# A change to a kernel

A Trainium2 kernel in raw Bass. Each change is traced through the code before it is run; then its result is given, and at the end why.

## The inputs

From the reference program:

~~~python
kernel_name = 'mk_seq_postln_d1_jaxref_r8_97cdf3'
_drawn_inputs = setup_inputs
def setup_inputs(seed: int=0):
    np.random.seed(seed)
    _w = jnp.asarray
    def _L0_attn_setup():
        import jax, jax.numpy as jnp
        import numpy as np
        D = 128
        B, L = (4, 1024)
        EPS = 1e-06
        key = jax.random.key(seed)
        ks = jax.random.split(key, 5)
        scale = 0.02
        X = jax.random.normal(ks[0], (B, L, D), dtype=jnp.float32)
        Wq = jax.random.normal(ks[1], (D, D), dtype=jnp.float32) * scale
        Wk = jax.random.normal(ks[2], (D, D), dtype=jnp.float32) * scale
        Wv = jax.random.normal(ks[3], (D, D), dtype=jnp.float32) * scale
        Wc = jax.random.normal(ks[4], (D, D), dtype=jnp.float32) * scale
        return {'X': X, 'Wq': Wq, 'Wk': Wk, 'Wv': Wv, 'Wc': Wc}
    _L0_attn_in = _L0_attn_setup()
    def _L0_ffn_setup():
        import jax, jax.numpy as jnp
        import numpy as np
        B, S, D, F, E, TOP_K = (4, 256, 128, 512, 8, 2)
        LN_EPS = 1e-05
        key = jax.random.key(seed)
        ks = jax.random.split(key, 4)
        sc = lambda fan_in: 1.0 / np.sqrt(fan_in)
        return {'x': jax.random.normal(ks[0], (B, S, D), jnp.float32), 'W1': jax.random.normal(ks[1], (E, D, F), jnp.float32) * sc(D), 'b1': jnp.zeros((E, F), jnp.float32), 'W2': jax.random.normal(ks[2], (E, F, D), jnp.float32) * sc(F), 'b2': jnp.zeros((E, D), jnp.float32), 'Wr': jax.random.normal(ks[3], (D, E), jnp.float32) * sc(D), 'br': jnp.zeros((E,), jnp.float32), 'gamma': jnp.ones((D,), jnp.float32), 'beta': jnp.zeros((D,), jnp.float32)}
    _L0_ffn_in = _L0_ffn_setup()
    _d = {'L0_attn_X': _L0_attn_in['X'], 'L0_attn_Wq': _L0_attn_in['Wq'], 'L0_attn_Wk': _L0_attn_in['Wk'], 'L0_attn_Wv': _L0_attn_in['Wv'], 'L0_attn_Wc': _L0_attn_in['Wc'], 'L0_ffn_W1': _L0_ffn_in['W1'], 'L0_ffn_b1': _L0_ffn_in['b1'], 'L0_ffn_W2': _L0_ffn_in['W2'], 'L0_ffn_b2': _L0_ffn_in['b2'], 'L0_ffn_Wr': _L0_ffn_in['Wr'], 'L0_ffn_br': _L0_ffn_in['br'], 'L0_ffn_gamma': _L0_ffn_in['gamma'], 'L0_ffn_beta': _L0_ffn_in['beta']}
    _x0 = _d['L0_attn_X']
    _d['L0_attn_X'] = jax.random.normal(jax.random.fold_in(jax.random.key(seed), 1), (8, 256, 128), dtype=_x0.dtype)
    del _x0
    return _d
def setup_inputs(seed=0):
    import zlib
    import numpy as np
    out = dict(_drawn_inputs(seed))
    spreads = {'L0_ffn_b1': (0.0, 0.341),
     'L0_ffn_b2': (0.0, 0.278),
     'L0_ffn_br': (0.0, 0.1),
     'L0_ffn_gamma': (1.0, 0.2),
     'L0_ffn_beta': (0.0, 0.1)}
    factors = {'L0_attn_Wq': 8.0, 'L0_attn_Wk': 8.0, 'L0_attn_Wv': 8.0, 'L0_attn_Wc': 8.0}
    for name, (base, spread) in spreads.items():
        noise = np.random.default_rng([zlib.crc32(name.encode()), seed]).standard_normal(out[name].shape)
        drawn = base * np.exp(spread * noise) if base else spread * noise
        out[name] = jnp.asarray(drawn.astype(out[name].dtype))
    for name, factor in factors.items():
        out[name] = (out[name] * factor).astype(out[name].dtype)
    return out
~~~

## The kernel

This version passes the check below. Lines that stand in the diff are not repeated here, as marked.

~~~python
import concourse.bass as bass
from concourse import mybir
from contextlib import ExitStack
F32 = mybir.dt.float32
U32 = mybir.dt.uint32
ALU = mybir.AluOpType
ACT = mybir.ActivationFunctionType
AX = mybir.AxisListType
ATTN_EPS = 1e-6
LN_EPS = 1e-5
TOP_K = 2
def attention_free_moe_block(nc, xt_d, x_d, wkvqc_d, w1b_d, w2_d, b2_d, wr_d, rows_d, ident_d, out_d):
    B, S, D = x_d.shape
    E = w1b_d.shape[0]
    NF = w2_d.shape[2] // D
    F = NF * D
# ... lines 17 to 23 stand in the diff
            return ctx.enter_context(nc.sbuf_tensor(name, shape, dt))
        def psum(name, shape, dt=F32):
            return ctx.enter_context(nc.psum_tensor(name, shape, dt))
        def sem(name):
            return ctx.enter_context(nc.semaphore(name))
        xt = sb("xt", [D, B * S])
        x_tok = sb("x_tok", [128, B * NT, D])
        wkvqc = sb("wkvqc", [D, 4 * D])
        wc_half = sb("wc_half", [D, D])
        wr = sb("wr", [D, E])
        rows = sb("rows", [128, E + 2 * D])
        ident = sb("ident", [128, 128])
        ones = sb("ones", [128, S])
        neg_half = sb("neg_half", [128, NT])
        br_row = rows[:, 0:E]
        gamma_row = rows[:, E:E + D]
        beta_row = rows[:, E + D:E + 2 * D]
# ... lines 41 to 86 stand in the diff
        kvq_ps = [bank[0:3], bank[5:8]]
        attn_ps = bank[3][:, 0:S]
        x1t_ps = bank[4][:, 0:S]
        logit_ps = bank[4][:, S:S + E]
        h_ps = [bank[0:2], bank[5:7]]
        out_ps = [bank[2], bank[7]]
        in_k = sem("in_k")
        in_xt = [sem(f"in_xt{n}") for n in range(G)]
        in_x = sem("in_x")
        in_small = sem("in_small")
        const_ok = sem("const_ok")
        wc_ok = sem("wc_ok")
        k_in_ps = sem("k_in_ps")
        v_in_ps = sem("v_in_ps")
        q_in_ps = sem("q_in_ps")
        k_exp_ok = sem("k_exp_ok")
        v_ok = sem("v_ok")
        q_tanh_ok = sem("q_tanh_ok")
        k_sum_ok = sem("k_sum_ok")
        k_inv_ok = sem("k_inv_ok")
        kv_ok = sem("kv_ok")
        kv_sum_ok = sem("kv_sum_ok")
        kv_gate_ok = sem("kv_gate_ok")
        o_t_ok = sem("o_t_ok")
        attn_in_ps = sem("attn_in_ps")
# ... lines 112 to 117 stand in the diff
        x1_ok = sem("x1_ok")
        x1t_in_ps = sem("x1t_in_ps")
        x1_t_ok = sem("x1_t_ok")
        logit_in_ps = sem("logit_in_ps")
        logits_ok = sem("logits_ok")
        top_ok = sem("top_ok")
        top_i_ok = sem("top_i_ok")
        top_d_ok = sem("top_d_ok")
        th8_ok = sem("th8_ok")
        den8_ok = sem("den8_ok")
        inv8_ok = sem("inv8_ok")
        exp8_ok = sem("exp8_ok")
        sum8_ok = sem("sum8_ok")
        isum8_ok = sem("isum8_ok")
# ... lines 132 to 140 stand in the diff
        b2w_ok = sem("b2w_ok")
        b2c_ok = sem("b2c_ok")
        x1_b2_ok = sem("x1_b2_ok")
        x1_beta_ok = sem("x1_beta_ok")
        y0_ok = sem("y0_ok")
        y_ok = sem("y_ok")
        z_ok = sem("z_ok")
        zg_ok = sem("zg_ok")
        u_ok = sem("u_ok")
        fin_ok = sem("fin_ok")
        out_dma = [sem(f"out_dma{p}") for p in range(2)]
        block = ctx.enter_context(nc.Block())
        @block.sync
# ... lines 154 to 183 stand in the diff
        def _(pe):
            def project(g):
                pe.wait_ge(in_xt[g], 16)
                cols = xt[:, g * GS:(g + 1) * GS]
                if g >= 2:
                    pe.wait_ge(k_exp_ok, g - 1)
                pe.matmul(kvq_ps[g % 2][0][:, :], wkvqc[:, 0:D], cols, start=True, stop=True).then_inc(k_in_ps, 1)
                if g >= 2:
                    pe.wait_ge(v_ok, g - 1)
                pe.matmul(kvq_ps[g % 2][1][:, :], wkvqc[:, D:2 * D], cols, start=True, stop=True).then_inc(v_in_ps, 1)
                if g >= 2:
# ... lines 195 to 274 stand in the diff
            act.dma_start(wr[:, :], wr_d).then_inc(in_small, 16)
            act.dma_start(rows[:, :], rows_d.partition_broadcast(128)).then_inc(in_small, 16)
            act.dma_start(ident[:, :], ident_d).then_inc(in_small, 16)
            act.dma_start(x_tok[:, :, :], x_d.rearrange("b (j t) d -> t (b j) d", t=128)).then_inc(in_x, 16)
            def keys(g):
                cols = slice(g * GS, (g + 1) * GS)
                act.wait_ge(k_in_ps, g + 1)
                nc.scalar.activation(k_exp[:, cols], kvq_ps[g % 2][0][:, :], ACT.Exp).then_inc(k_exp_ok, 1)
                act.wait_ge(v_in_ps, g + 1)
                nc.scalar.copy(v_sb[:, cols], kvq_ps[g % 2][1][:, :]).then_inc(v_ok, 1)
                act.wait_ge(q_in_ps, g + 1)
                nc.scalar.activation(q_tanh[:, cols], kvq_ps[g % 2][2][:, :], ACT.Tanh,
                                     scale=0.5).then_inc(q_tanh_ok, 1)
            def norm(n, src, dst, b, done):
                act.wait_ge(shift_ok[n], b + 1)
                for t in range(NT):
# ... lines 291 to 536 stand in the diff
    from concourse.bass_utils import run_bass_kernel_spmd as _run
    X = _np.asarray(inputs["L0_attn_X"])
    W1, W2 = _np.asarray(inputs["L0_ffn_W1"]), _np.asarray(inputs["L0_ffn_W2"])
    B, S, D = X.shape
    E, _, F = W1.shape
    NF = F // D
    row = lambda *names: [_np.asarray(inputs[n]).reshape(1, -1) for n in names]
    arrays = {
        "xt": X.transpose(2, 0, 1).reshape(D, B * S),
        "x": X,
        "wkvqc": _np.concatenate([_np.asarray(inputs["L0_attn_W" + n]) for n in "kvqc"], axis=1),
        "w1b": _np.concatenate([W1, _np.asarray(inputs["L0_ffn_b1"]).reshape(E, NF, D).transpose(0, 2, 1)], axis=2),
        "w2": W2.reshape(E, NF, D, D).transpose(0, 2, 1, 3).reshape(E, D, NF * D),
        "b2": _np.asarray(inputs["L0_ffn_b2"]),
        "wr": _np.asarray(inputs["L0_ffn_Wr"]),
        "rows": _np.concatenate(row("L0_ffn_br", "L0_ffn_gamma", "L0_ffn_beta"), axis=1),
        "ident": _np.eye(128, dtype=_np.float32),
    }
    arrays = {n: _np.ascontiguousarray(a) for n, a in arrays.items()}
    nc = _bacc.Bacc("TRN2", target_bir_lowering=False, num_devices=1)
    aps = [nc.dram_tensor("in_" + n, a.shape, F32, kind="ExternalInput").ap() for n, a in arrays.items()]
    out = nc.dram_tensor("out", X.shape, F32, kind="ExternalOutput").ap()
    attention_free_moe_block(nc, *aps, out)
    r = _run(nc, [{"in_" + n: a for n, a in arrays.items()}], core_ids=[0])
    return r.results[0]["out"]
~~~

## The check

Each version is built for the chip and then run in the instruction-level simulator with its race detector on. The run must end, and the outputs must be finite and agree with the reference within bounds. A version can fail by a data race, a semaphore race, a deadlock, NaN or inf, wrong values, a read of memory that it has not written, or a refusal by the build. The simulator fills memory that was never written with NaN and refuses most reads of bytes that still belong to an earlier tile.

## Change 1, to the kernel above

~~~diff
--- before.py
+++ after.py
@@ -17,7 +17,8 @@
     NT = S // 128
     GB = 512 // S
     G, GS = B // GB, GB * S
-    AHEAD = 2
+    WARM = 7
+    R = 4
     assert D == 128 and S == 256 and B % 2 == 0 and B >= 4
     with ExitStack() as ctx:
         def sb(name, shape, dt=F32):
@@ -41,46 +42,47 @@
         k_exp = sb("k_exp", [D, B * S])
         v_sb = sb("v_sb", [D, B * S])
         q_tanh = sb("q_tanh", [D, B * S])
-        k_sum = [sb(f"k_sum{p}", [D, S]) for p in range(2)]
-        k_inv = [sb(f"k_inv{p}", [D, S]) for p in range(2)]
-        kv = [sb(f"kv{p}", [D, S]) for p in range(2)]
-        kv_sum = [sb(f"kv_sum{p}", [D, S]) for p in range(2)]
-        kv_gate = [sb(f"kv_gate{p}", [D, S]) for p in range(2)]
-        o_t = [sb(f"o_t{p}", [D, S]) for p in range(2)]
-        res1 = [sb(f"res1_{p}", [128, NT, D]) for p in range(2)]
-        x1 = [sb(f"x1_{p}", [128, NT, D]) for p in range(2)]
-        x1_t = [sb(f"x1_t{p}", [D, S]) for p in range(2)]
-        x1_sum = [sb(f"x1_sum{p}", [D, 1]) for p in range(2)]
-        logits = [sb(f"logits{p}", [128, E]) for p in range(2)]
-        top = [sb(f"top{p}", [128, E]) for p in range(2)]
-        top_i = [sb(f"top_i{p}", [128, E], U32) for p in range(2)]
-        top_d = [sb(f"top_d{p}", [128, E]) for p in range(2)]
-        th8 = [sb(f"th8_{p}", [128, E]) for p in range(2)]
-        den8 = [sb(f"den8_{p}", [128, E]) for p in range(2)]
-        inv8 = [sb(f"inv8_{p}", [128, E]) for p in range(2)]
-        exp8 = [sb(f"exp8_{p}", [128, E]) for p in range(2)]
-        sum8 = [sb(f"sum8_{p}", [128, 1]) for p in range(2)]
-        isum8 = [sb(f"isum8_{p}", [128, 1]) for p in range(2)]
-        dp = [sb(f"dp{p}", [128, 1]) for p in range(2)]
-        th2 = [sb(f"th2_{p}", [128, 1]) for p in range(2)]
-        w_top = [sb(f"w_top{p}", [128, TOP_K]) for p in range(2)]
-        w1b = [sb(f"w1b{s}", [D, F + NF]) for s in range(2 * TOP_K)]
-        w2 = [sb(f"w2_{s}", [128, NF, D]) for s in range(2 * TOP_K)]
-        b2 = [sb(f"b2_{s}", [128, D]) for s in range(2 * TOP_K)]
+        k_sum = [sb(f"k_sum{p}", [D, S]) for p in range(R)]
+        k_inv = [sb(f"k_inv{p}", [D, S]) for p in range(R)]
+        kv = [sb(f"kv{p}", [D, S]) for p in range(R)]
+        kv_sum = [sb(f"kv_sum{p}", [D, S]) for p in range(R)]
+        kv_gate = [sb(f"kv_gate{p}", [D, S]) for p in range(R)]
+        o_t = [sb(f"o_t{p}", [D, S]) for p in range(R)]
+        res1 = [sb(f"res1_{p}", [128, NT, D]) for p in range(R)]
+        x1 = [sb(f"x1_{p}", [128, NT, D]) for p in range(R)]
+        x1_t = [sb(f"x1_t{p}", [D, S]) for p in range(R)]
+        x1_sum = [sb(f"x1_sum{p}", [D, 1]) for p in range(R)]
+        logits = [sb(f"logits{p}", [128, E]) for p in range(R)]
+        top = [sb(f"top{p}", [128, E]) for p in range(R)]
+        top_i = [sb(f"top_i{p}", [128, E], U32) for p in range(R)]
+        top_d = [sb(f"top_d{p}", [128, E]) for p in range(R)]
+        th8 = [sb(f"th8_{p}", [128, E]) for p in range(R)]
+        den8 = [sb(f"den8_{p}", [128, E]) for p in range(R)]
+        inv8 = [sb(f"inv8_{p}", [128, E]) for p in range(R)]
+        exp8 = [sb(f"exp8_{p}", [128, E]) for p in range(R)]
+        sum8 = [sb(f"sum8_{p}", [128, 1]) for p in range(R)]
+        isum8 = [sb(f"isum8_{p}", [128, 1]) for p in range(R)]
+        dp = [sb(f"dp{p}", [128, 1]) for p in range(R)]
+        th2 = [sb(f"th2_{p}", [128, 1]) for p in range(R)]
+        w_top = [sb(f"w_top{p}", [128, TOP_K]) for p in range(R)]
+        w1b = [sb(f"w1b{s}", [D, F + NF]) for s in range(R * TOP_K)]
+        w2 = [sb(f"w2_{s}", [128, NF, D]) for s in range(R * TOP_K)]
+        b2 = [sb(f"b2_{s}", [128, D]) for s in range(R * TOP_K)]
         h_t = [sb(f"h_t{k}", [128, NF, S]) for k in range(TOP_K)]
         b2w = [sb(f"b2w{k}", [128, D]) for k in range(TOP_K)]
         b2c = sb("b2c", [128, D])
-        x1_b2 = [sb(f"x1_b2_{p}", [128, NT, D]) for p in range(2)]
-        x1_beta = [sb(f"x1_beta{p}", [128, NT, D]) for p in range(2)]
+        x1_b2 = [sb(f"x1_b2_{p}", [128, NT, D]) for p in range(R)]
+        x1_beta = [sb(f"x1_beta{p}", [128, NT, D]) for p in range(R)]
         y0 = sb("y0", [128, NT, D])
-        y = sb("y", [128, NT, D])
+        y = [sb(f"y_{p}", [128, NT, D]) for p in range(2)]
         z = sb("z", [128, NT, D])
         zg = sb("zg", [128, NT, D])
-        u = sb("u", [128, NT, D])
+        u = [sb(f"u_{p}", [128, NT, D]) for p in range(2)]
         fin = [sb(f"fin{p}", [128, NT, D]) for p in range(2)]
         stats = [sb(f"stats{n}", [128, NT, 6]) for n in range(3)]
         mv = [sb(f"mv{n}", [128, NT, 2]) for n in range(3)]
         var_eps = [sb(f"var_eps{n}", [128, NT]) for n in range(3)]
+        neg_mean = [sb(f"neg_mean{n}", [128, NT]) for n in range(3)]
         rstd = [sb(f"rstd{n}", [128, NT]) for n in range(3)]
         shift = [sb(f"shift{n}", [128, NT]) for n in range(3)]
         bank = [psum(f"bank{n}", [128, 512]) for n in range(8)]
@@ -112,6 +114,7 @@
         res1_ok = sem("res1_ok")
         stats_ok = [sem(f"stats_ok{n}") for n in range(3)]
         mv_ok = [sem(f"mv_ok{n}") for n in range(3)]
+        neg_mean_ok = [sem(f"neg_mean_ok{n}") for n in range(3)]
         eps_ok = [sem(f"eps_ok{n}") for n in range(3)]
         rstd_ok = [sem(f"rstd_ok{n}") for n in range(3)]
         shift_ok = [sem(f"shift_ok{n}") for n in range(3)]
@@ -132,9 +135,9 @@
         dp_ok = sem("dp_ok")
         th2_ok = sem("th2_ok")
         w_top_ok = sem("w_top_ok")
-        w1_in = [sem(f"w1_in{s}") for s in range(2 * TOP_K)]
-        w2_in = [sem(f"w2_in{s}") for s in range(2 * TOP_K)]
-        b2_in = [sem(f"b2_in{s}") for s in range(2 * TOP_K)]
+        w1_in = [sem(f"w1_in{s}") for s in range(R * TOP_K)]
+        w2_in = [sem(f"w2_in{s}") for s in range(R * TOP_K)]
+        b2_in = [sem(f"b2_in{s}") for s in range(R * TOP_K)]
         h_in_ps = sem("h_in_ps")
         h_ok = sem("h_ok")
         out_in_ps = sem("out_in_ps")
@@ -154,30 +157,30 @@
         def _(sp):
             for g in range(G):
                 sp.dma_start(xt[:, g * GS:(g + 1) * GS], xt_d[:, g * GS:(g + 1) * GS]).then_inc(in_xt[g], 16)
-            def fetch(b, p, i):
+            def fetch(b):
                 sp.wait_ge(top_i_ok, b + 1)
+                if b >= R:
+                    sp.wait_ge(out_in_ps, TOP_K * (b - R + 1))
+                    sp.wait_ge(x1_b2_ok, b - R + 1)
                 for k in range(TOP_K):
-                    s = TOP_K * p + k
-                    e = sp.value_load(top_i[p][0:1, k:k + 1], min_val=0, max_val=E - 1)
-                    if not (isinstance(b, int) and b < 2):
-                        sp.wait_ge(out_in_ps, 2 * b - 3 + k)
-                        sp.wait_ge(x1_b2_ok, b - 1)
+                    s = TOP_K * (b % R) + k
+                    e = sp.value_load(top_i[b % R][0:1, k:k + 1], min_val=0, max_val=E - 1)
                     sp.dma_start(w1b[s][:, :], w1b_d[bass.ds(e, 1), :, :].rearrange("e p n -> (e p) n")
                                  ).then_inc(w1_in[s], 16)
                     sp.dma_start(w2[s][:, :, :].rearrange("p c d -> p (c d)"),
                                  w2_d[bass.ds(e, 1), :, :].rearrange("e p n -> (e p) n")).then_inc(w2_in[s], 16)
                     sp.dma_start(b2[s][:, :], b2_d[bass.ds(e, 1), :].partition_broadcast(128)
                                  .rearrange("p e d -> p (e d)")).then_inc(b2_in[s], 16)
-            def store(b, p):
+            def store(b):
                 sp.wait_ge(fin_ok, b + 1)
-                sp.dma_start(out_d[bass.ds(b, 1), :, :].rearrange("b (j t) d -> t (b j) d", t=128),
-                             fin[p][:, :, :]).then_inc(out_dma[p], 16)
+                sp.dma_start(out_d[b, :, :].rearrange("(j t) d -> t j d", t=128),
+                             fin[b % 2][:, :, :]).then_inc(out_dma[b % 2], 16)
             for b in range(B):
-                fetch(b, b % 2, b // 2)
-                if b >= AHEAD + 1:
-                    store(b - AHEAD - 1, (b - AHEAD - 1) % 2)
-            for b in range(B - AHEAD - 1, B):
-                store(b, b % 2)
+                fetch(b)
+                if b >= 3:
+                    store(b - 3)
+            for b in range(B - 3, B):
+                store(b)
             for p in range(2):
                 sp.wait_ge(out_dma[p], 16 * (B // 2))
         @block.tensor
@@ -195,80 +198,85 @@
                     pe.wait_ge(q_tanh_ok, g - 1)
                 pe.matmul(kvq_ps[g % 2][2][:, :], wkvqc[:, 2 * D:3 * D], cols, start=True,
                           stop=True).then_inc(q_in_ps, 1)
-            def attn_out(b, p):
+            def attn_out(b):
                 pe.wait_ge(o_t_ok, b + 1)
-                if isinstance(b, int) and b == 0:
+                if b == 0:
                     pe.wait_ge(wc_ok, 1)
                 else:
                     pe.wait_ge(res1_ok, b)
                 for t in range(NT):
-                    mm = pe.matmul(attn_ps[:, t * D:(t + 1) * D], o_t[p][:, t * 128:(t + 1) * 128], wc_half[:, :],
+                    mm = pe.matmul(attn_ps[:, t * D:(t + 1) * D], o_t[b % R][:, t * 128:(t + 1) * 128], wc_half[:, :],
                                    start=True, stop=True)
                 mm.then_inc(attn_in_ps, 1)
-            def transpose_x1(b, p):
+            def transpose_x1(b):
                 pe.wait_ge(x1_ok, b + 1)
-                if isinstance(b, int) and b == 0:
+                if b == 0:
                     pe.wait_ge(in_small, 48)
                 else:
                     pe.wait_ge(logits_ok, b)
                 for t in range(NT):
-                    mm = pe.transpose(x1t_ps[:, t * 128:(t + 1) * 128], x1[p][:, t, :], ident[:, :])
+                    mm = pe.transpose(x1t_ps[:, t * 128:(t + 1) * 128], x1[b % R][:, t, :], ident[:, :])
                 mm.then_inc(x1t_in_ps, 1)
-            def router(b, p):
+            def router(b):
                 pe.wait_ge(x1_t_ok, b + 1)
-                pe.matmul(logit_ps, x1_sum[p][:, 0:1].to_broadcast([D, 128]), wr[:, :], start=True,
+                pe.matmul(logit_ps, x1_sum[b % R][:, 0:1].to_broadcast([D, 128]), wr[:, :], start=True,
                           stop=True).then_inc(logit_in_ps, 1)
-            def up(b, p, k, i):
-                s = TOP_K * p + k
-                pe.wait_ge(w1_in[s], 16 * (i + 1))
-                if p == 0 and isinstance(i, int) and i == 0:
+            def up(b, k):
+                s = TOP_K * (b % R) + k
+                pe.wait_ge(w1_in[s], 16 * (b // R + 1))
+                if b == 0:
                     pe.wait_ge(v_ok, G - 1 + k)
+                else:
+                    pe.wait_ge(h_ok, TOP_K * (b - 1) + k + 1)
                 for c in range(NF):
                     mm = pe.matmul(h_ps[k][c // 2][:, (c % 2) * S:(c % 2 + 1) * S], w1b[s][:, c * D:(c + 1) * D],
-                                   x1_t[p][:, :], start=True, stop=True)
+                                   x1_t[b % R][:, :], start=True, stop=True)
                     if c % 2:
                         mm.then_inc(h_in_ps, 1)
-            def down(b, p, k, i):
-                s = TOP_K * p + k
-                q = 2 * b + k
-                pe.wait_ge(w2_in[s], 16 * (i + 1))
-                pe.wait_ge(h_ok, q + 1)
-                if k == 0 and not (isinstance(b, int) and b < 2):
+            def down(b, k):
+                s = TOP_K * (b % R) + k
+                pe.wait_ge(w2_in[s], 16 * (b // R + 1))
+                pe.wait_ge(h_ok, TOP_K * b + k + 1)
+                if k == 0 and b < 2:
+                    pe.wait_ge(q_tanh_ok, G - 1 + b)
+                if k == 0 and b >= 2:
                     pe.wait_ge(y_ok, b - 1)
-                if k == 0 and isinstance(b, int) and b < 2:
-                    pe.wait_ge(q_tanh_ok, G - 1 + b)
                 for t in range(NT):
                     for c in range(NF):
-                        mm = pe.matmul(out_ps[p][:, k * S + t * D:k * S + (t + 1) * D],
+                        mm = pe.matmul(out_ps[b % 2][:, k * S + t * D:k * S + (t + 1) * D],
                                        h_t[k][:, c, t * 128:(t + 1) * 128], w2[s][:, c, :],
                                        start=(c == 0), stop=(c == NF - 1))
                 mm.then_inc(out_in_ps, 1)
+            pe.wait_ge(const_ok, 1)
+            for n in range(WARM):
+                pe.matmul(bank[4][:, 0:S], ones[:, 0:128], ones[:, :], start=True, stop=True)
             pe.wait_ge(in_k, 16)
             project(0)
             project(1)
-            attn_out(0, 0)
+            attn_out(0)
             project(2)
-            transpose_x1(0, 0)
-            attn_out(1, 1)
-            router(0, 0)
+            transpose_x1(0)
+            attn_out(1)
+            router(0)
             project(3)
-            transpose_x1(1, 1)
-            router(1, 1)
-            up(0, 0, 0, 0)
+            transpose_x1(1)
+            router(1)
+            up(0, 0)
+            attn_out(2)
             for b in range(B):
-                p, i = b % 2, b // 2
-                ahead = b + AHEAD < B
-                if ahead:
-                    attn_out(b + AHEAD, p)
-                up(b, p, 1, i)
-                down(b, p, 0, i)
-                if ahead:
-                    transpose_x1(b + AHEAD, p)
+                if 0 < b and b + 2 < B:
+                    transpose_x1(b + 2)
+                up(b, 1)
+                if b == 0:
+                    transpose_x1(b + 2)
+                if b + 2 < B:
+                    router(b + 2)
+                if b + 3 < B:
+                    attn_out(b + 3)
+                down(b, 0)
                 if b + 1 < B:
-                    up(b + 1, 1 - p, 0, (b + 1) // 2)
-                if ahead:
-                    router(b + AHEAD, p)
-                down(b, p, 1, i)
+                    up(b + 1, 0)
+                down(b, 1)
         @block.scalar
         def _(act):
             act.dma_start(wkvqc[:, :], wkvqc_d).then_inc(in_k, 16)
@@ -291,246 +299,333 @@
                     a = nc.scalar.activation(dst[:, t, :], src[:, t, :], ACT.Identity, bias=shift[n][:, t:t + 1],
                                              scale=rstd[n][:, t:t + 1])
                 a.then_inc(done, 1)
-            def norm1(b, p):
-                if not (isinstance(b, int) and b < 2):
-                    act.wait_ge(x1_b2_ok, b - 1)
-                    act.wait_ge(x1_beta_ok, b - 1)
-                norm(0, res1[p], x1[p], b, x1_ok)
-            def evacuate_x1t(b, p):
+            def norm1(b):
+                if b >= R:
+                    act.wait_ge(x1_beta_ok, b - R + 1)
+                norm(0, res1[b % R], x1[b % R], b, x1_ok)
+            def evacuate_x1t(b):
                 act.wait_ge(x1t_in_ps, b + 1)
-                nc.scalar.activation(x1_t[p][:, :], x1t_ps, ACT.Identity,
-                                     accum_out=x1_sum[p][:, :]).then_inc(x1_t_ok, 1)
-            def gelu(b, p, k):
-                q = 2 * b + k
+                nc.scalar.activation(x1_t[b % R][:, :], x1t_ps, ACT.Identity,
+                                     accum_out=x1_sum[b % R][:, :]).then_inc(x1_t_ok, 1)
+            def gelu(b, k):
+                q = TOP_K * b + k
+                if b >= 1:
+                    act.wait_ge(out_in_ps, q - 1)
                 for c in range(NF):
                     if c % 2 == 0:
                         act.wait_ge(h_in_ps, NF // 2 * q + c // 2 + 1)
-                    if c == 0 and not (isinstance(b, int) and b < 1):
-                        act.wait_ge(out_in_ps, q - 1)
                     a = nc.scalar.activation(h_t[k][:, c, :], h_ps[k][c // 2][:, (c % 2) * S:(c % 2 + 1) * S],
-                                             ACT.Gelu, bias=w1b[TOP_K * p + k][:, F + c:F + c + 1])
+                                             ACT.Gelu, bias=w1b[TOP_K * (b % R) + k][:, F + c:F + c + 1])
                 a.then_inc(h_ok, 1)
-            def router_tanh8(b, p):
+            def router_tanh8(b):
                 act.wait_ge(top_d_ok, b + 1)
-                nc.scalar.activation(th8[p][:, :], top_d[p][:, :], ACT.Tanh, scale=0.5).then_inc(th8_ok, 1)
-            def router_tanh2(b, p):
+                nc.scalar.activation(th8[b % R][:, :], top_d[b % R][:, :], ACT.Tanh, scale=0.5).then_inc(th8_ok, 1)
+            def router_tanh2(b):
                 act.wait_ge(dp_ok, b + 1)
-                nc.scalar.activation(th2[p][:, :], dp[p][:, :], ACT.Tanh, scale=0.5).then_inc(th2_ok, 1)
+                nc.scalar.activation(th2[b % R][:, :], dp[b % R][:, :], ACT.Tanh, scale=0.5).then_inc(th2_ok, 1)
             def norm2(b):
-                norm(1, y, z, b, z_ok)
-            def norm3(b, p):
-                if not (isinstance(b, int) and b < 2):
-                    act.wait_ge(out_dma[p], 16 * ((b - p) // 2))
-                norm(2, u, fin[p], b, fin_ok)
+                norm(1, y[b % 2], z, b, z_ok)
+            def norm3(b):
+                if b >= 2:
+                    act.wait_ge(out_dma[b % 2], 16 * (b // 2))
+                norm(2, u[b % 2], fin[b % 2], b, fin_ok)
             keys(0)
             keys(1)
-            norm1(0, 0)
+            norm1(0)
             keys(2)
-            evacuate_x1t(0, 0)
-            norm1(1, 1)
+            evacuate_x1t(0)
+            norm1(1)
             keys(3)
-            evacuate_x1t(1, 1)
-            router_tanh8(0, 0)
-            router_tanh2(0, 0)
-            router_tanh8(1, 1)
-            gelu(0, 0, 0)
+            router_tanh8(0)
+            evacuate_x1t(1)
+            gelu(0, 0)
+            norm1(2)
+            router_tanh8(1)
             for b in range(B + 1):
-                p = b % 2
-                ahead = b + AHEAD < B
+                if 0 < b and b + 2 < B:
+                    evacuate_x1t(b + 2)
                 if b < B:
-                    gelu(b, p, 1)
+                    gelu(b, 1)
+                if b == 0:
+                    evacuate_x1t(b + 2)
+                if b > 0:
+                    norm2(b - 1)
+                if b + 3 < B:
+                    norm1(b + 3)
+                if b < B:
+                    router_tanh2(b)
+                if b + 2 < B:
+                    router_tanh8(b + 2)
                 if b + 1 < B:
-                    router_tanh2(b + 1, 1 - p)
-                if ahead:
-                    norm1(b + AHEAD, p)
-                if b > 0:
-                    norm2(b - 1)
-                if ahead:
-                    evacuate_x1t(b + AHEAD, p)
-                if b + 1 < B:
-                    gelu(b + 1, 1 - p, 0)
-                if b > 0:
-                    norm3(b - 1, 1 - p)
-                if ahead:
-                    router_tanh8(b + AHEAD, p)
+                    gelu(b + 1, 0)
+                if b > 0:
+                    norm3(b - 1)
         @block.vector
         def _(dve):
+            def cols(a, b):
+                return a[:, b * S:(b + 1) * S]
+            def sum_keys(b):
+                dve.wait_ge(k_exp_ok, b // GB + 1)
+                nc.vector.tensor_tensor_scan(k_sum[b % R][:, :], ones[:, :], cols(k_exp, b), ATTN_EPS, ALU.mult,
+                                             ALU.add).then_inc(k_sum_ok, 1)
+            def invert_keys(b):
+                dve.wait_ge(k_sum_ok, b + 1)
+                nc.vector.reciprocal(k_inv[b % R][:, :], k_sum[b % R][:, :]).then_inc(k_inv_ok, 1)
+            def sum_kv(b):
+                dve.wait_ge(kv_ok, b + 1)
+                nc.vector.tensor_tensor_scan(kv_sum[b % R][:, :], ones[:, :], kv[b % R][:, :], 0.0, ALU.mult,
+                                             ALU.add).then_inc(kv_sum_ok, 1)
+            def gate_kv(b):
+                dve.wait_ge(q_tanh_ok, b // GB + 1)
+                dve.wait_ge(kv_sum_ok, b + 1)
+                nc.vector.scalar_tensor_tensor(out=kv_gate[b % R][:, :], in0=cols(q_tanh, b), scalar=1.0,
+                                               in1=kv_sum[b % R][:, :], op0=ALU.add,
+                                               op1=ALU.mult).then_inc(kv_gate_ok, 1)
+            def attend(b):
+                dve.wait_ge(kv_gate_ok, b + 1)
+                dve.wait_ge(k_inv_ok, b + 1)
+                nc.vector.tensor_tensor(o_t[b % R][:, :], kv_gate[b % R][:, :], k_inv[b % R][:, :],
+                                        ALU.mult).then_inc(o_t_ok, 1)
+            def add_x(b):
+                dve.wait_ge(attn_in_ps, b + 1)
+                nc.vector.tensor_tensor(res1[b % R][:, :, :], attn_ps.rearrange("p (j d) -> p j d", d=D),
+                                        x_tok[:, b * NT:(b + 1) * NT, :], ALU.add).then_inc(res1_ok, 1)
+            def tile_stats(n, src, b, ready):
+                dve.wait_ge(ready, b + 1)
+                for t in range(NT):
+                    nc.vector.bn_stats(stats[n][:, t, :], src[:, t, :]).then_inc(stats_ok[n], 1)
+                for t in range(NT):
+                    dve.wait_ge(stats_ok[n], NT * b + t + 1)
+                    nc.vector.bn_aggr(mv[n][:, t, :], stats[n][:, t, :]).then_inc(mv_ok[n], 1)
+            def prepare_norm(n, b):
+                dve.wait_ge(mv_ok[n], NT * (b + 1))
+                nc.vector.tensor_scalar(var_eps[n][:, :], mv[n][:, :, 1], LN_EPS, None, ALU.add).then_inc(eps_ok[n], 1)
+                nc.vector.tensor_scalar(neg_mean[n][:, :], mv[n][:, :, 0], -1.0, None,
+                                        ALU.mult).then_inc(neg_mean_ok[n], 1)
+            def add_br(b):
+                dve.wait_ge(logit_in_ps, b + 1)
+                nc.vector.scalar_tensor_tensor(out=logits[b % R][:, :], in0=logit_ps, scalar=1.0 / S, in1=br_row,
+                                               op0=ALU.mult, op1=ALU.add).then_inc(logits_ok, 1)
+            def sort_logits(b):
+                dve.wait_ge(logits_ok, b + 1)
+                nc.vector.max(top[b % R][:, :], logits[b % R][:, :]).then_inc(top_ok, 1)
+            def find_experts(b):
+                dve.wait_ge(top_ok, b + 1)
+                nc.vector.max_index(top_i[b % R][:, :], top[b % R][:, :], logits[b % R][:, :]).then_inc(top_i_ok, 1)
+            def below_top(b):
+                nc.vector.tensor_scalar(top_d[b % R][:, :], top[b % R][:, :], top[b % R][:, 0:1], None,
+                                        ALU.subtract).then_inc(top_d_ok, 1)
+            def exp_denominator(b):
+                dve.wait_ge(th8_ok, b + 1)
+                nc.vector.tensor_scalar(den8[b % R][:, :], th8[b % R][:, :], -1.0, 1.0, ALU.mult,
+                                        ALU.add).then_inc(den8_ok, 1)
+            def exp_inverse(b):
+                dve.wait_ge(den8_ok, b + 1)
+                nc.vector.reciprocal(inv8[b % R][:, :], den8[b % R][:, :]).then_inc(inv8_ok, 1)
+            def exp_value(b):
+                dve.wait_ge(inv8_ok, b + 1)
+                nc.vector.tensor_scalar(exp8[b % R][:, :], inv8[b % R][:, :], 2.0, -1.0, ALU.mult,
+                                        ALU.add).then_inc(exp8_ok, 1)
+            def exp_sum(b):
+                dve.wait_ge(exp8_ok, b + 1)
+                nc.vector.tensor_reduce(sum8[b % R][:, :], exp8[b % R][:, :], AX.X, ALU.add).then_inc(sum8_ok, 1)
+            def exp_sum_inverse(b):
+                dve.wait_ge(sum8_ok, b + 1)
+                nc.vector.reciprocal(isum8[b % R][:, :], sum8[b % R][:, :]).then_inc(isum8_ok, 1)
+            def top_two_apart(b):
+                dve.wait_ge(isum8_ok, b + 1)
+                nc.vector.scalar_tensor_tensor(out=dp[b % R][:, :], in0=exp8[b % R][:, 0:1],
+                                               scalar=exp8[b % R][:, 1:2], in1=isum8[b % R][:, :],
+                                               op0=ALU.subtract, op1=ALU.mult).then_inc(dp_ok, 1)
+            def top_weights(b):
+                dve.wait_ge(th2_ok, b + 1)
+                nc.vector.tensor_scalar(w_top[b % R][:, 0:1], th2[b % R][:, :], 0.5, 0.5, ALU.mult, ALU.add)
+                nc.vector.tensor_scalar(w_top[b % R][:, 1:2], th2[b % R][:, :], -0.5, 0.5, ALU.mult,
+                                        ALU.add).then_inc(w_top_ok, 1)
+            def combine_first(b):
+                dve.wait_ge(x1_b2_ok, b + 1)
+                dve.wait_ge(out_in_ps, TOP_K * (b + 1))
+                nc.vector.scalar_tensor_tensor(out=y0[:, :, :], in0=expert_out(b, 0), scalar=w_top[b % R][:, 0:1],
+                                               in1=x1_b2[b % R][:, :, :], op0=ALU.mult,
+                                               op1=ALU.add).then_inc(y0_ok, 1)
+            def combine_second(b):
+                dve.wait_ge(y0_ok, b + 1)
+                nc.vector.scalar_tensor_tensor(out=y[b % 2][:, :, :], in0=expert_out(b, 1),
+                                               scalar=w_top[b % R][:, 1:2], in1=y0[:, :, :], op0=ALU.mult,
+                                               op1=ALU.add).then_inc(y_ok, 1)
+            def expert_out(b, k):
+                return out_ps[b % 2][:, k * S:(k + 1) * S].rearrange("p (j d) -> p j d", d=D)
+            def add_x1(b):
+                dve.wait_ge(zg_ok, b + 1)
+                nc.vector.tensor_tensor(u[b % 2][:, :, :], zg[:, :, :], x1_beta[b % R][:, :, :],
+                                        ALU.add).then_inc(u_ok, 1)
             nc.vector.memset(ones[:, :], 1.0).then_inc(const_ok, 1)
             nc.vector.memset(neg_half[:, :], -0.5).then_inc(const_ok, 1)
             dve.wait_ge(in_k, 16)
             nc.vector.tensor_scalar(wc_half[:, :], wkvqc[:, 3 * D:4 * D], 0.5, None, ALU.mult).then_inc(wc_ok, 1)
-            def cols(a, b):
-                return a[:, bass.ds(b * S, S)]
-            def group(b):
-                return min(b // GB, G - 1) if isinstance(b, int) else b // GB
-            def attn_denominator(b, p):
-                dve.wait_ge(k_exp_ok, group(b) + 1)
-                nc.vector.tensor_tensor_scan(k_sum[p][:, :], ones[:, :], cols(k_exp, b), ATTN_EPS, ALU.mult,
-                                             ALU.add).then_inc(k_sum_ok, 1)
-                dve.wait_ge(k_sum_ok, b + 1)
-                nc.vector.reciprocal(k_inv[p][:, :], k_sum[p][:, :]).then_inc(k_inv_ok, 1)
-            def attn_numerator(b, p):
-                dve.wait_ge(v_ok, group(b) + 1)
-                nc.vector.tensor_tensor(kv[p][:, :], cols(k_exp, b), cols(v_sb, b), ALU.mult).then_inc(kv_ok, 1)
-                dve.wait_ge(kv_ok, b + 1)
-                nc.vector.tensor_tensor_scan(kv_sum[p][:, :], ones[:, :], kv[p][:, :], 0.0, ALU.mult,
-                                             ALU.add).then_inc(kv_sum_ok, 1)
-                dve.wait_ge(q_tanh_ok, group(b) + 1)
-                dve.wait_ge(kv_sum_ok, b + 1)
-                nc.vector.scalar_tensor_tensor(out=kv_gate[p][:, :], in0=cols(q_tanh, b), scalar=1.0,
-                                               in1=kv_sum[p][:, :], op0=ALU.add, op1=ALU.mult).then_inc(kv_gate_ok, 1)
-                dve.wait_ge(kv_gate_ok, b + 1)
-                dve.wait_ge(k_inv_ok, b + 1)
-                nc.vector.tensor_tensor(o_t[p][:, :], kv_gate[p][:, :], k_inv[p][:, :],
-                                        ALU.mult).then_inc(o_t_ok, 1)
-            def mean_var(n, src, b):
-                for t in range(NT):
-                    st = nc.vector.bn_stats(stats[n][:, t, :], src[:, t, :])
-                st.then_inc(stats_ok[n], 1)
-                dve.wait_ge(stats_ok[n], b + 1)
-                for t in range(NT):
-                    ag = nc.vector.bn_aggr(mv[n][:, t, :], stats[n][:, t, :])
-                ag.then_inc(mv_ok[n], 1)
-            def ln1(b, p):
-                dve.wait_ge(attn_in_ps, b + 1)
-                if isinstance(b, int) and b == 0:
-                    dve.wait_ge(in_x, 16)
-                nc.vector.tensor_tensor(res1[p][:, :, :], attn_ps.rearrange("p (j d) -> p j d", d=D),
-                                        x_tok[:, bass.ds(b * NT, NT), :], ALU.add).then_inc(res1_ok, 1)
-                dve.wait_ge(res1_ok, b + 1)
-                mean_var(0, res1[p], b)
-            def choose(b, p):
-                dve.wait_ge(logit_in_ps, b + 1)
-                nc.vector.scalar_tensor_tensor(out=logits[p][:, :], in0=logit_ps, scalar=1.0 / S, in1=br_row,
-                                               op0=ALU.mult, op1=ALU.add).then_inc(logits_ok, 1)
-                dve.wait_ge(logits_ok, b + 1)
-                nc.vector.max(top[p][:, :], logits[p][:, :]).then_inc(top_ok, 1)
-                dve.wait_ge(top_ok, b + 1)
-                nc.vector.max_index(top_i[p][:, :], top[p][:, :], logits[p][:, :]).then_inc(top_i_ok, 1)
-                nc.vector.tensor_scalar(top_d[p][:, :], top[p][:, :], top[p][:, 0:1], None,
-                                        ALU.subtract).then_inc(top_d_ok, 1)
-            def soft_max(b, p):
-                dve.wait_ge(th8_ok, b + 1)
-                nc.vector.tensor_scalar(den8[p][:, :], th8[p][:, :], -1.0, 1.0, ALU.mult, ALU.add).then_inc(den8_ok, 1)
-                dve.wait_ge(den8_ok, b + 1)
-                nc.vector.reciprocal(inv8[p][:, :], den8[p][:, :]).then_inc(inv8_ok, 1)
-                dve.wait_ge(inv8_ok, b + 1)
-                nc.vector.tensor_scalar(exp8[p][:, :], inv8[p][:, :], 2.0, -1.0, ALU.mult, ALU.add).then_inc(exp8_ok, 1)
-                dve.wait_ge(exp8_ok, b + 1)
-                nc.vector.tensor_reduce(sum8[p][:, :], exp8[p][:, :], AX.X, ALU.add).then_inc(sum8_ok, 1)
-                dve.wait_ge(sum8_ok, b + 1)
-                nc.vector.reciprocal(isum8[p][:, :], sum8[p][:, :]).then_inc(isum8_ok, 1)
-                dve.wait_ge(isum8_ok, b + 1)
-                nc.vector.scalar_tensor_tensor(out=dp[p][:, :], in0=exp8[p][:, 0:1], scalar=exp8[p][:, 1:2],
-                                               in1=isum8[p][:, :], op0=ALU.subtract, op1=ALU.mult).then_inc(dp_ok, 1)
-            def weights(b, p):
-                dve.wait_ge(th2_ok, b + 1)
-                nc.vector.tensor_scalar(w_top[p][:, 0:1], th2[p][:, :], 0.5, 0.5, ALU.mult, ALU.add)
-                nc.vector.tensor_scalar(w_top[p][:, 1:2], th2[p][:, :], -0.5, 0.5, ALU.mult,
-                                        ALU.add).then_inc(w_top_ok, 1)
-            def combine(b, p):
-                v = out_ps[p][:, :].rearrange("p (k j d) -> p k j d", k=TOP_K, d=D)
-                dve.wait_ge(x1_b2_ok, b + 1)
-                dve.wait_ge(out_in_ps, 2 * b + 2)
-                nc.vector.scalar_tensor_tensor(out=y0[:, :, :], in0=v[:, 0], scalar=w_top[p][:, 0:1],
-                                               in1=x1_b2[p][:, :, :], op0=ALU.mult, op1=ALU.add).then_inc(y0_ok, 1)
-                dve.wait_ge(y0_ok, b + 1)
-                nc.vector.scalar_tensor_tensor(out=y[:, :, :], in0=v[:, 1], scalar=w_top[p][:, 1:2],
-                                               in1=y0[:, :, :], op0=ALU.mult, op1=ALU.add).then_inc(y_ok, 1)
-                dve.wait_ge(y_ok, b + 1)
-                mean_var(1, y, b)
-            def residual(b, p):
-                dve.wait_ge(zg_ok, b + 1)
-                nc.vector.tensor_tensor(u[:, :, :], zg[:, :, :], x1_beta[p][:, :, :], ALU.add).then_inc(u_ok, 1)
-                dve.wait_ge(u_ok, b + 1)
-                mean_var(2, u, b)
             dve.wait_ge(const_ok, 2)
-            attn_denominator(0, 0)
-            attn_numerator(0, 0)
-            attn_denominator(1, 1)
+            sum_keys(0)
+            invert_keys(0)
+            sum_kv(0)
+            sum_keys(1)
+            gate_kv(0)
+            attend(0)
+            dve.wait_ge(in_x, 16)
             dve.wait_ge(in_small, 48)
-            ln1(0, 0)
-            attn_numerator(1, 1)
-            ln1(1, 1)
-            choose(0, 0)
-            attn_denominator(2, 0)
-            soft_max(0, 0)
-            attn_numerator(2, 0)
-            weights(0, 0)
-            choose(1, 1)
+            invert_keys(1)
+            add_x(0)
+            sum_kv(1)
+            tile_stats(0, res1[0], 0, res1_ok)
+            prepare_norm(0, 0)
+            gate_kv(1)
+            attend(1)
+            sum_keys(2)
+            invert_keys(2)
+            add_x(1)
+            sum_kv(2)
+            tile_stats(0, res1[1], 1, res1_ok)
+            prepare_norm(0, 1)
+            gate_kv(2)
+            add_br(0)
+            sort_logits(0)
+            attend(2)
+            find_experts(0)
+            below_top(0)
+            sum_keys(3)
+            add_x(2)
+            sum_kv(3)
+            tile_stats(0, res1[2], 2, res1_ok)
+            prepare_norm(0, 2)
+            add_br(1)
+            gate_kv(3)
+            sort_logits(1)
+            exp_denominator(0)
+            find_experts(1)
+            below_top(1)
+            exp_inverse(0)
+            invert_keys(3)
+            exp_value(0)
+            attend(3)
+            exp_sum(0)
             for b in range(B + 1):
-                p = b % 2
-                ahead = b + AHEAD < B
+                last, now, soon, attn, far = b - 1, b, b + 2, b + 3, b + 4
+                if b > 0:
+                    combine_first(last)
+                if now < B:
+                    exp_sum_inverse(now)
+                if b > 0:
+                    combine_second(last)
+                if now < B:
+                    top_two_apart(now)
+                if b > 0:
+                    tile_stats(1, y[last % 2], last, y_ok)
+                if far < B:
+                    sum_keys(far)
+                if b > 0:
+                    prepare_norm(1, last)
+                if soon < B:
+                    add_br(soon)
+                if far < B:
+                    invert_keys(far)
+                if soon < B:
+                    sort_logits(soon)
+                if attn < B:
+                    add_x(attn)
+                if soon < B:
+                    find_experts(soon)
+                    below_top(soon)
+                if attn < B:
+                    tile_stats(0, res1[attn % R], attn, res1_ok)
+                if now < B:
+                    top_weights(now)
+                if attn < B:
+                    prepare_norm(0, attn)
+                if far < B:
+                    sum_kv(far)
                 if b + 1 < B:
-                    soft_max(b + 1, 1 - p)
-                if ahead:
-                    ln1(b + AHEAD, p)
-                if b > 0:
-                    combine(b - 1, 1 - p)
-                if b + AHEAD + 1 < B:
-                    attn_denominator(b + AHEAD + 1, 1 - p)
+                    exp_denominator(b + 1)
+                if b > 0:
+                    add_x1(last)
                 if b + 1 < B:
-                    weights(b + 1, 1 - p)
-                if b > 0:
-                    residual(b - 1, 1 - p)
-                if b + AHEAD + 1 < B:
-                    attn_numerator(b + AHEAD + 1, 1 - p)
-                if ahead:
-                    choose(b + AHEAD, p)
+                    exp_inverse(b + 1)
+                if far < B:
+                    gate_kv(far)
+                if b > 0:
+                    tile_stats(2, u[last % 2], last, u_ok)
+                if b + 1 < B:
+                    exp_value(b + 1)
+                if far < B:
+                    attend(far)
+                if b > 0:
+                    prepare_norm(2, last)
+                if b + 1 < B:
+                    exp_sum(b + 1)
         @block.gpsimd
         def _(pool):
+            def k_times_v(b):
+                pool.wait_ge(k_exp_ok, b // GB + 1)
+                pool.wait_ge(v_ok, b // GB + 1)
+                if b >= R:
+                    pool.wait_ge(kv_sum_ok, b - R + 1)
+                nc.gpsimd.tensor_tensor(kv[b % R][:, :], k_exp[:, b * S:(b + 1) * S], v_sb[:, b * S:(b + 1) * S],
+                                        ALU.mult).then_inc(kv_ok, 1)
             def rsqrt(n, b):
-                pool.wait_ge(mv_ok[n], b + 1)
-                nc.gpsimd.tensor_scalar(var_eps[n][:, :], mv[n][:, :, 1], LN_EPS, None, ALU.add).then_inc(eps_ok[n], 1)
                 pool.wait_ge(eps_ok[n], b + 1)
                 nc.gpsimd.tensor_tensor(rstd[n][:, :], var_eps[n][:, :], neg_half[:, :], ALU.pow).then_inc(rstd_ok[n], 1)
+                pool.wait_ge(neg_mean_ok[n], b + 1)
                 pool.wait_ge(rstd_ok[n], b + 1)
-                for t in range(NT):
-                    s = nc.gpsimd.tensor_scalar(shift[n][:, t:t + 1], mv[n][:, t, 0:1], rstd[n][:, t:t + 1], -1.0,
-                                                ALU.mult, ALU.mult)
-                s.then_inc(shift_ok[n], 1)
-            def bias_terms(b, p, i):
+                nc.gpsimd.tensor_tensor(shift[n][:, :], neg_mean[n][:, :], rstd[n][:, :],
+                                        ALU.mult).then_inc(shift_ok[n], 1)
+            def weigh_b2(b):
                 pool.wait_ge(w_top_ok, b + 1)
                 for k in range(TOP_K):
-                    s = TOP_K * p + k
-                    pool.wait_ge(b2_in[s], 16 * (i + 1))
-                    m = nc.gpsimd.tensor_scalar(b2w[k][:, :], b2[s][:, :], w_top[p][:, k:k + 1], 1.0, ALU.mult,
+                    s = TOP_K * (b % R) + k
+                    pool.wait_ge(b2_in[s], 16 * (b // R + 1))
+                    m = nc.gpsimd.tensor_scalar(b2w[k][:, :], b2[s][:, :], w_top[b % R][:, k:k + 1], 1.0, ALU.mult,
                                                 ALU.mult)
                 m.then_inc(b2w_ok, 1)
                 pool.wait_ge(b2w_ok, b + 1)
                 nc.gpsimd.tensor_tensor(b2c[:, :], b2w[0][:, :], b2w[1][:, :], ALU.add).then_inc(b2c_ok, 1)
+            def add_b2(b):
                 pool.wait_ge(b2c_ok, b + 1)
                 pool.wait_ge(x1_ok, b + 1)
-                if not (isinstance(b, int) and b < 2):
-                    pool.wait_ge(y0_ok, b - 1)
-                    pool.wait_ge(u_ok, b - 1)
-                nc.gpsimd.tensor_tensor(x1_b2[p][:, :, :], x1[p][:, :, :],
+                nc.gpsimd.tensor_tensor(x1_b2[b % R][:, :, :], x1[b % R][:, :, :],
                                         b2c[:, :].unsqueeze(1).to_broadcast([128, NT, D]), ALU.add
                                         ).then_inc(x1_b2_ok, 1)
-                nc.gpsimd.tensor_tensor(x1_beta[p][:, :, :], x1[p][:, :, :],
+            def add_beta(b):
+                pool.wait_ge(x1_ok, b + 1)
+                nc.gpsimd.tensor_tensor(x1_beta[b % R][:, :, :], x1[b % R][:, :, :],
                                         beta_row.unsqueeze(1).to_broadcast([128, NT, D]), ALU.add
                                         ).then_inc(x1_beta_ok, 1)
             def scale_gamma(b):
                 pool.wait_ge(z_ok, b + 1)
                 nc.gpsimd.tensor_tensor(zg[:, :, :], z[:, :, :], gamma_row.unsqueeze(1).to_broadcast([128, NT, D]),
                                         ALU.mult).then_inc(zg_ok, 1)
+            k_times_v(0)
+            k_times_v(1)
             pool.wait_ge(const_ok, 2)
             rsqrt(0, 0)
+            k_times_v(2)
             rsqrt(0, 1)
+            k_times_v(3)
             pool.wait_ge(in_small, 48)
-            bias_terms(0, 0, 0)
+            rsqrt(0, 2)
             for b in range(B + 1):
-                p = b % 2
-                ahead = b + AHEAD < B
-                if ahead:
-                    rsqrt(0, b + AHEAD)
+                if b + 4 < B:
+                    k_times_v(b + 4)
                 if b > 0:
                     rsqrt(1, b - 1)
+                if b < B:
+                    add_beta(b)
+                if b > 0:
                     scale_gamma(b - 1)
+                if b + 3 < B:
+                    rsqrt(0, b + 3)
+                if b < B:
+                    weigh_b2(b)
+                    add_b2(b)
+                if b > 0:
                     rsqrt(2, b - 1)
-                if b + 1 < B:
-                    bias_terms(b + 1, 1 - p, (b + 1) // 2)
-_OUT = (8, 256, 128)
 def kernel(**inputs):
     import numpy as _np
     import concourse.bacc as _bacc
~~~

### Trace

1. The diff, in order.
- Constants: `AHEAD` goes; `WARM = 7` and `R = 4` come.
- Buffers: the per-batch ones except `fin` go from two to four copies, the expert weight slots from 4 to 8; `y` and `u` become pairs; `neg_mean` is new.
- Semaphores: `neg_mean_ok` is new; `w1_in`, `w2_in`, `b2_in` go to 8 each.
- sync: `fetch` and `store` index by `b % R` and `b % 2`, with new waits.
- tensor: warm-up matmuls into bank 4, new waits in `up`, new call order.
- scalar: new order, `norm1` runs three batches ahead, `router_tanh2` moves into the loop.
- vector: small functions interleaved by hand; `prepare_norm` takes over `var_eps` from gpsimd and computes the new `neg_mean`.
- gpsimd: `k_times_v` is new, `rsqrt` is shorter, `bias_terms` is split in three.

2. Weight slots. `s = TOP_K * (b % R) + k` covers 0..7. For b = 4, `sp.wait_ge(out_in_ps, TOP_K * (b - R + 1))` asks for 2, both `down` calls of batch 0. These waited on `h_ok`, so the gelu bias reads are finished too. The wait on `x1_b2_ok` at 1 covers the b2 reads. The arrival thresholds `16 * (b // R + 1)` are 16 for b = 0..3 and 32 for b = 4..7. Slot reuse is ordered.

3. Warm-up. Does anyone else touch bank 4 then? The matmuls need `const_ok` 1, the first vector memset, which fills `ones`. Transposes follow on the same tensor queue and the first scalar read waits for `x1t_in_ps`. PSUM writes land in issue order, by the Trainium skill's page "PSUM — Partial Sum Buffer". Bank 4 is safe.

4. Reuse of h banks. `up(0, 0)` waits `v_ok` 3, so banks 0 and 1 have been read for group 2; `up(0, 1)` waits 4 for banks 5 and 6. Later calls wait `h_ok` at `TOP_K * (b - 1) + k + 1`, exactly the gelu that read `h_ps[k]`. `down(b, 0)` waits `q_tanh_ok` 3 or 4, then `y_ok` at b - 1. These match their readers.

5. x1 reuse. `norm1(4)` waits `x1_beta_ok` 1, yet `add_beta(0)` precedes `add_b2(0)`, which also reads `x1[0]`. Can the overwrite come first? `norm` also waits `shift_ok[0]` 5, from gpsimd's `rsqrt(0, 4)` in trip 1, behind `add_b2(0)` of trip 0. Each core handles its instructions in order, so completion of the later one covers the earlier. That suspicion does not hold.

6. Norm 0's single buffers. `rsqrt(0, b + 3)` overwrites `rstd[0]`, read by `norm1(b + 2)`. It follows `add_x(b + 3)`, hence `attn_out(b + 3)`, hence the earlier `transpose_x1(b + 2)`, which waited `x1_ok` b + 3. The chain holds.

7. Now progress through the prologue. Scalar runs `keys(0)`, `keys(1)`, `norm1(0)`, `keys(2)`, `evacuate_x1t(0)`, `norm1(1)`, `keys(3)`, `router_tanh8(0)`, `evacuate_x1t(1)`, `gelu(0, 0)`, `norm1(2)`, `router_tanh8(1)`. Vector's `prepare_norm(0, 0)`, `(0, 1)` and `(0, 2)` all stand in its prologue, and `below_top(0)`, which feeds `router_tanh8(0)`, stands before `add_x(2)`. Tensor's `attn_out(2)` needs `o_t_ok` 3, from `attend(2)` ahead of `add_x(2)`. The prologue finishes, with `eps_ok[0]` at 3 and `th2_ok` at 0.

8. Trip b = 0 on scalar, in order: `gelu(0, 1)`, `evacuate_x1t(2)`, then `norm1(3)`, then `router_tanh2(0)`. Inside `norm1(3)` the call `norm(0, ...)` starts with `act.wait_ge(shift_ok[n], b + 1)`, that is `shift_ok[0]` ≥ 4. The rsqrt calls for batches 0, 1 and 2 give only 3.

9. The fourth increment comes from gpsimd's `rsqrt(0, 3)` in its trip 0. It begins with `pool.wait_ge(eps_ok[n], b + 1)`, so `eps_ok[0]` ≥ 4. The only increment of `eps_ok[0]` is in `prepare_norm(0, b)` on vector; the fourth is `prepare_norm(0, 3)`.

10. Trip b = 0 on vector with `now` = 0, `soon` = 2, `attn` = 3, `far` = 4: `exp_sum_inverse(0)`, `top_two_apart(0)`, `sum_keys(4)`, `add_br(2)`, `invert_keys(4)`, `sort_logits(2)`, `add_x(3)`, `find_experts(2)`, `below_top(2)`, `tile_stats(0, res1[3], 3, res1_ok)`, `top_weights(0)`, and only then `prepare_norm(0, 3)`. `top_weights(0)` starts with `dve.wait_ge(th2_ok, b + 1)`, so `th2_ok` ≥ 1.

11. Is there another source for `th2_ok`? Its only increment is in `router_tanh2`, called only in the scalar loop, `router_tanh2(b)` after `norm1(b + 3)`. So scalar holds at `norm1(3)` before it can issue `router_tanh2(0)`; vector holds at `top_weights(0)` before `prepare_norm(0, 3)`; gpsimd holds at `rsqrt(0, 3)`. The Trainium skill's page "TensorE: Matmul & The Clock Gate" calls the scalar and vector queues strict FIFO, so nothing behind a wait overtakes it.

12. Could the cycle start later or be escaped? `add_br(2)` and `add_x(3)` are reachable: `transpose_x1(2)` needs `x1_ok` 3 from the prologue's `norm1(2)`, `router(2)` needs `evacuate_x1t(2)`, which stands before `norm1(3)`, and `attn_out(3)` follows with `o_t_ok` 4 and `res1_ok` 3. So all engines arrive at the cycle on every schedule.

13. Remaining places, briefly. `store(b - 3)` behind `fetch(b)` makes `norm3(b)` depend on `fetch(b + 1)`, which needs `top_i_ok` from vector trip b - 1: no cycle. `kv` reuse waits on `kv_sum_ok`. `y` and `u` rewrites stand behind `zg_ok` waits. Gpsimd's new operands are all SBUF.

14. Weighing: the buffer and bank checks close. The three-engine cycle of `shift_ok[0]`, `eps_ok[0]` and `th2_ok` is certain in the first loop trip, before any output is stored. The forecast is that the run stops with scalar at `shift_ok[0]` ≥ 4, vector at `th2_ok` ≥ 1 and gpsimd at `eps_ok[0]` ≥ 4.

Verdict before the run: it deadlocks (chance of passing: 2 in 100).

### Result

The version deadlocked.

~~~text
DeadlockException: Deadlock detected!
simulate(): machine quiescent with 17 timeline(s) still parked — deadlock:
  core 0 I-1262: parked on SemWait { wait: SyncWait { sync_type: semaphore, id: 156, ant_name: Some("th2_ok"), wait_mode: sem_ge_imm, wait_value: Some(1), wait_reg: None }, receive_overhead_ns: 7 }
  core 0 I-1753: parked on SemWait { wait: SyncWait { sync_type: semaphore, id: 132, ant_name: Some("eps_ok0"), wait_mode: sem_ge_imm, wait_value: Some(4), wait_reg: None }, receive_overhead_ns: 35 }
  core 0 I-205: parked on SemWait { wait: SyncWait { sync_type: semaphore, id: 147, ant_name: Some("top_i_ok"), wait_mode: sem_ge_imm, wait_value: Some(4), wait_reg: None }, receive_overhead_ns: 0 }
  core 0 I-581: parked on SemWait { wait: SyncWait { sync_type: semaphore, id: 141, ant_name: Some("x1_ok"), wait_mode: sem_ge_imm, wait_value: Some(4), wait_reg: None }, receive_overhead_ns: 12 }
[cut]
~~~

## Trying a fix

Steps 8 to 11 found it: vector parks on `th2_ok` at 1 and gpsimd on `eps_ok0` at 4, while scalar waits in `norm1(3)`, likely in the cut lines. `top_i_ok` and `x1_ok` at 4 follow. `prepare_norm(0, attn)` must precede `top_weights(now)`.

~~~diff
--- before.py
+++ after.py
@@ -537,8 +537,8 @@
                 if attn < B:
                     tile_stats(0, res1[attn % R], attn, res1_ok)
+                if attn < B:
+                    prepare_norm(0, attn)
                 if now < B:
                     top_weights(now)
-                if attn < B:
-                    prepare_norm(0, attn)
                 if far < B:
                     sum_kv(far)
~~~

`prepare_norm(0, attn)` then waits only on `mv_ok[0]`, so `rsqrt(0, b + 3)` and `norm1(b + 3)` finish, `router_tanh2(b)` follows and `top_weights(b)` proceeds. The swap adds no buffer or count. `var_eps[0]` stays protected because `add_x(b + 3)` follows the earlier `norm1(b + 2)`, and `w_top` is still written before the next `combine_first`. The remaining risk is a race the deadlock hid in later trips; the rings and single buffers seem ordered. Chance of passing: 88 in 100.

The patched version passed the check.

The run confirms that the build and the check pass with the swap; the patched version was not run on a chip. The patch cures the fault: it removes one edge of the cycle and keeps the four-deep rings. It gives up only the earlier place of `top_weights(now)`. "must precede" is too strong: scalar could instead issue `router_tanh2(b)` before `norm1(b + 3)`, since its wait `dp_ok` comes from `top_two_apart(b)`.

## Why change 1 failed

The rule, from the code: an engine cannot pass an unmet wait in its own stream, so a wait must not need, directly or through other engines, an increment queued behind it. Before the change scalar issued `router_tanh2(b + 1, 1 - p)` ahead of `norm1(b + AHEAD, p)`, and gpsimd's `rsqrt` computed `var_eps` itself. A chip would hang too (not run): the Trainium skill's page "Debugging Trainium Hangs" lists an unsatisfiable set of semaphore waits as a usual cause.

The trace in hindsight. The forecast of the trace was right, with the right cause; steps 8 to 11 decided it and hold against the code. Scalar's wait is not among the printed lines; the code places it at `shift_ok[0]` ≥ 4, because the fourth increment needs gpsimd to pass its printed wait on `eps_ok0`. Step 1 is inexact where it says that `router_tanh2` moves into the loop: the old loop already called `router_tanh2(b + 1, 1 - p)`, and only the batch 0 call leaves the prologue. Step 12's claim that tensor work still reaches `attn_out(3)` is borne out by tensor's parked wait on `x1_ok` ≥ 4, which belongs to the next trip. The closed checks of steps 2 to 6 and 13 fit the pass of the patched version, which shows only that the checker raised nothing there.

To carry over. When a software-pipelined loop is reordered by hand on several engines, trace the waits of the prologue and of the loop trips engine by engine, and check that no call's wait depends, through the other queues, on an increment issued later on its own queue.
